# A change to a kernel

A Trainium2 kernel in raw Bass. Each change is traced through the code before it is run; then its result is given, and at the end why.

## The inputs

From the reference program:

~~~python
kernel_name = 'mk_perceiver_d2_seqx_r4_09e98b'
~~~

The reference program's inputs, by name, type and shape:

~~~text
x: float32 [8, 64, 256]
ctx_1024: float32 [8, 1024, 256]
fside_Bx16xSxS2_0: float32 [8, 16, 64, 1024]
L0_xattn_Wq: float32 [256, 256]
L0_xattn_Wk: float32 [256, 256]
L0_xattn_Wv: float32 [256, 256]
L0_xattn_Wo: float32 [256, 256]
L0_xattn_W1: float32 [1024, 256]
L0_xattn_b1: float32 [1024]
L0_xattn_W2: float32 [256, 1024]
L0_xattn_b2: float32 [256]
L0_xattn_g1: float32 [256]
L0_xattn_be1: float32 [256]
L0_xattn_g2: float32 [256]
L0_xattn_be2: float32 [256]
L0_attn_Ww: float32 [256, 256]
L0_attn_Wr: float32 [256, 256]
L0_attn_decay: float32 [4]
L0_attn_log_alpha: float32 [4]
L0_ffn_Wg: float32 [8, 256, 1024]
L0_ffn_Wu: float32 [8, 256, 1024]
L0_ffn_Wd: float32 [8, 1024, 256]
L1_xattn_Wq: float32 [256, 1024]
L1_xattn_Wkv: float32 [256, 2048]
L1_xattn_Wout: float32 [1024, 256]
L1_xattn_bout: float32 [256]
L1_attn_W_qkv: float32 [768, 256]
L1_attn_W_proj: float32 [256, 256]
L1_attn_b_proj: float32 [256]
L1_attn_ln_gamma: float32 [256]
L1_attn_ln_beta: float32 [256]
L1_attn_spatial_centers: float32 [256, 2]
L1_ffn_Wr: float32 [8, 256]
L1_ffn_br: float32 [8]
L1_ffn_W1: float32 [8, 1024, 256]
L1_ffn_b1: float32 [8, 1024]
L1_ffn_W2: float32 [8, 256, 1024]
L1_ffn_b2: float32 [8, 256]
~~~

## The kernel

This version passes the check below. Parts that the changes do not touch are left out, as marked.

~~~python
import numpy as np
import concourse.bass as bass
from concourse import mybir
from concourse.alu_op_type import AluOpType as ALU
F32 = mybir.dt.float32
F32R = mybir.dt.float32r
ACT = mybir.ActivationFunctionType
AX = mybir.AxisListType
P = 128
B, S, D = 8, 64, 256
TOK = B * S
NT = TOK // P
KC = D // P
KEYS = 1024
KT = KEYS // P
H, DK = 16, 16
FF, FC = 1024, 8
NEXP = 8
MH, MD = 4, 64
LEVELS = 6
XH, XD = 16, 64
GRP, GI = 8, 8
GM = KEYS // S
EPS = 1e-5
BIG = 1e30
def const_layout():
    p = np.arange(P)[:, None]
    c = np.arange(P)[None, :]
    c8 = np.arange(8)[None, :]
    i, j = c, p
    same = (i // S) == (j // S)
    parts = {
        "ident": (p == c),
        "head8": (p // DK == c8),
        "pair32": (p // 64 == np.arange(32)[None, :] // DK),
        "pick64": (p % 64 == np.arange(64)[None, :]),
        "half2": ((p % 32) // DK == np.arange(2)[None, :]),
        "group": np.where(p % GI == c % GI, 0.0, -BIG),
        "upper": same & (i > j),
        "dist": np.where(same & (i > j), i - j, 0),
        "low0": same & (p % 2 == 1) & (c == p - 1),
        "first": np.broadcast_to(8.0 - c8, (P, 8)),
        "rowsel": np.concatenate([np.broadcast_to(p == e, (P, P)) for e in range(NEXP)], 1),
    }
    for k in range(LEVELS):
        s = 2 ** k
        parts[f"up{k}"] = (i // (2 * s) == j // (2 * s)) & (i // s % 2 == 1) & (j // s % 2 == 0)
    at, where, cols = 0, {}, []
    for name, a in parts.items():
        a = np.asarray(a, np.float32)
        where[name] = (at, at + a.shape[1])
        at += a.shape[1]
        cols.append(a)
    return where, np.concatenate(cols, 1)
CONST_AT, CONST = const_layout()
NVEC = 8
V_B2, V_G2, V_BE2, V_BOUT, V_BPROJ, V_LNG, V_LNB, V_RBR = range(NVEC)
class Chain:
    def __init__(self, eng, sem):
        self.eng, self.sem, self.base, self.n = eng, sem, 0, 0
    def add(self, ins):
        self.n += 1
        return ins.then_inc(self.sem, 1)
    def sync(self):
        self.eng.wait_ge(self.sem, self.base + self.n)
    def step(self, ins):
        self.add(ins)
        self.sync()
    def enter(self, i, per):
        self.before, self.per = self.base + self.n, per
        self.base, self.n = i * per + self.before, 0
    def leave(self, times):
        assert self.n == self.per, self.n
        self.base, self.n = self.before + times * self.per, 0
def perceiver(nc, A, out):
    sems = {}
    def sem(name):
        if name not in sems:
            sems[name] = nc.alloc_semaphore(name)
        return sems[name]
    def sb(name, *shape):
        return nc.alloc_sbuf_tensor(name, [P, *shape], F32)
# ... lines 83 to 88 left out
    aT = sb("aT", KC, TOK)
# ... lines 90 to 93 left out
    xnT_h = nc.alloc_sbuf_tensor("xnT_h", [P, KC, TOK], F32R)
    xnT_l = nc.alloc_sbuf_tensor("xnT_l", [P, KC, TOK], F32R)
    arena_base = nc.sbuf_base
    arena = sb("arena", 36000)
    PS = nc.alloc_psum_tensor("PS", [P, 8, 512], F32)
    def C(name):
        a, b = CONST_AT[name]
        return consts[:, a:b]
    class Carve:
        def __init__(self, at=0):
            self.at = at
        def __call__(self, *shape):
            n = int(np.prod(shape))
            v = arena[:, self.at:self.at + n]
            self.at += n
            assert self.at <= 36000, self.at
            if len(shape) == 1:
                return v
            names = "abcd"[:len(shape)]
            return v.rearrange(f"p ({' '.join(names)}) -> p {' '.join(names)}",
                               **{k: s for k, s in zip(names[1:], shape[1:])})
    def carve_r(carve, name, *shape):
        t = nc.alloc_sbuf_tensor_at(name, [P, *shape], F32R, offset=arena_base + 4 * carve.at)
        carve.at += int(np.prod(shape))
        assert carve.at <= 36000, carve.at
        return t
    def wide(ap):
        return ap.bitcast(F32)
    def bank(n, k=1):
        return PS[:, n:n + k, :].rearrange("p a b -> p (a b)")
    def bcast(ap, axis, shape):
        return ap.unsqueeze(axis).to_broadcast([ap.shape[0], *shape])
    def settle(eng, name):
        eng.sem_inc(sem(f"waited_{name}"), 1)
    stats = small[:, 0:24].rearrange("p (t s) -> p t s", t=NT)
    mv = small[:, 24:32].rearrange("p (t s) -> p t s", t=NT)
# ... lines 130 to 136 left out
    pT = ca(4, KT, P)
    rsum0, nmax0, rinv0 = ca(8), ca(8), ca(4)
    ca.at = after_w
    ring = ca(8, KEYS)
    ctxT0 = hT[:].rearrange("p a b -> p (a b)")[:, 0:KC * KEYS].rearrange("p (k n) -> p k n", k=KC)
    v0 = hT[:].rearrange("p a b -> p (a b)")[:, KC * KEYS:].rearrange("p (k n) -> p k n", k=KT)
    ctx_h, ctx_l = carve_r(ca, "ctx_h", KC, KEYS), carve_r(ca, "ctx_l", KC, KEYS)
    kT_h, kT_l = carve_r(ca, "kT_h", KC, KEYS), carve_r(ca, "kT_l", KC, KEYS)
    qz_h, qz_l = carve_r(ca, "qz_h", KC, 8, S), carve_r(ca, "qz_l", KC, 8, S)
    q_h, q_l = carve_r(ca, "q_h", KC, TOK), carve_r(ca, "q_l", KC, TOK)
    wk_h, wk_l = carve_r(ca, "wk_h", KC, D), carve_r(ca, "wk_l", KC, D)
# ... lines 148 to 150 left out
    rdiag = ca(4, 32)
    osel, osel2 = ca(S), ca(S)
# ... lines 153 to 155 left out
    MT, IT, T, TT, CT, X = (cb(MH, NT, P) for _ in range(6))
# ... lines 157 to 160 left out
    CW = 6 * P
# ... lines 162 to 168 left out
    U = cd(KC, XH, TOK)
# ... lines 170 to 210 left out
    def ln_act(act, k):
        act.wait_ge(sem("ln_var"), k)
        act.activation(std, var_eps, ACT.Sqrt).then_inc(sem("ln_std"), 1)
    def tr_pe(pe, k, src, b0=0):
        pe.wait_ge(sem("tr_src"), k)
        for kc in range(KC):
            for t in range(NT):
                last = pe.transpose(PS[:, b0 + kc, t * P:(t + 1) * P],
                                    src[:, t, kc * P:(kc + 1) * P], C("ident"))
            last.then_inc(sem("tr_ps"), 1)
    def tr_dve(dve, k, dst, b0=0, affine=None):
        dve.wait_ge(sem("tr_ps"), 2 * k - 1)
        if affine:
            dve.tensor_scalar(dst[:, 0], bank(b0), cols[:, 0:1], cols[:, 2:3], ALU.mult,
                              ALU.add).then_inc(sem("tr_sb"), 1)
        else:
            dve.tensor_copy(dst[:, 0], bank(b0)).then_inc(sem("tr_sb"), 1)
    def tr_act(act, k, dst, b0=0, affine=None):
        act.wait_ge(sem("tr_ps"), 2 * k)
        if affine:
            act.activation(dst[:, 1], bank(b0 + 1), ACT.Identity, scale=cols[:, 1:2],
                           bias=cols[:, 3:4]).then_inc(sem("tr_sb"), 1)
        else:
            act.copy(dst[:, 1], bank(b0 + 1)).then_inc(sem("tr_sb"), 1)
    def split_act(act, k, b0=0):
        act.wait_ge(sem("tr_ps"), 2 * k)
        for kc in range(KC):
            act.copy(xnT_h[:, kc], bank(b0 + kc)).then_inc(sem("tr_h"), 1)
    def split_dve(dve, n, b0=0):
        for kc in range(KC):
            dve.wait_ge(sem("tr_h"), 2 * n + kc - 1)
            dve.tensor_tensor(xnT_l[:, kc], bank(b0 + kc), wide(xnT_h[:, kc]), ALU.subtract)\
               .then_inc(sem("tr_l"), 1)
    def mm3(pe, out, a, b, start=True, stop=True):
        pe.matmul(out, a[0], b[0], start=start, stop=False)
        pe.matmul(out, a[0], b[1], start=False, stop=False)
        return pe.matmul(out, a[1], b[0], start=False, stop=stop)
    def tok_mm(pe, lhsT, rhs, b0, s, n=D):
        kk = lhsT.shape[1]
        for t in range(NT):
            for k in range(kk):
                last = pe.matmul(PS[:, b0 + t // 2, (t % 2) * D:(t % 2) * D + n],
                                 lhsT[:, k, t * P:(t + 1) * P], rhs[:, k, 0:n],
                                 start=k == 0, stop=k == kk - 1)
            if t % 2:
                last.then_inc(s, 1)
    def two(ap, i):
        return ap[:, 2 * i:2 * i + 2, :].rearrange("p a b -> p (a b)")
    def vec(i):
        return bcast(vecs[:, i, :], 1, (2, D))
    def pair(ap, i):
        return ap[:, 2 * i:2 * i + 2, :]
    def bankpair(b):
        return PS[:, b, :].rearrange("p (a b) -> p a b", a=2)
    with nc.Block() as block:
        @block.sync
        def _(sp):
            sp.dma_start(x_tok[:], A["x"].rearrange("(t p) d -> p t d", p=P)).then_inc(sem("in_x"), 16)
            sp.dma_start(consts[:], A["consts"]).then_inc(sem("in_const"), 16)
            def w_in(dst, src, s):
                sp.dma_start(dst, src.rearrange("(k p) n -> p k n", p=P)).then_inc(sem(s), 16)
# ... lines 272 to 274 left out
            with sp.Fori(0, B) as b:
                sp.wait_ge(sem("a_cl"), b * 2 + 1)
                settle(sp, "sp")
                sp.dma_start(ctxT0, A["ctxT"][bass.ds(b, 1)].rearrange("a (k p) n -> p (a k) n", p=P))\
                  .then_inc(sem("a_ctx_in"), 16)
                for u in range(8):
                    sp.wait_ge(sem("a_tps"), b * 16 + 2 * u + 3)
                    settle(sp, "sp")
                    sp.dma_start(ring[:, u, :],
                                 A["bias"][bass.ds(b, 1), 2 * u:2 * u + 2].rearrange("a h q k -> (a h q) k"))\
                      .then_inc(sem(f"a_bias_in{u}"), 16)
            sp.wait_ge(sem("a_ot"), 2 * B + 1)
            w_in(wo0, A["wo0"], "in_wo0")
            w_in(w1_0, A["w1_0"], "in_w12")
# ... lines 289 to 333 left out
        def _(pe):
            pe.sem_inc(sem("a_tps"), 16)
            for e2 in range(2):
                pe.sem_inc(sem(f"f_wfree{e2}"), 1)
            pe.sem_inc(sem("d_sim"), 1)
            pe.sem_inc(sem("d_w"), 1)
            pe.sem_inc(sem("c_dn"), 4)
            pe.sem_inc(sem("f_dn"), 4)
            pe.wait_ge(sem("in_const"), 16)
            tr_pe(pe, 1, xn_tok)
            pe.wait_ge(sem("in_wq0"), 16)
            pe.wait_ge(sem("tr_sb"), 2)
            for mo in range(KC):
                for ki in range(KC):
                    last = pe.matmul(bank(2 + mo), wq0[:, ki, mo * P:(mo + 1) * P], xnT[:, ki],
                                     start=ki == 0, stop=ki == KC - 1)
                last.then_inc(sem("a_qps"), 1)
            def keys(b):
                pe.wait_ge(sem("a_cl"), b * 2 + 3)
                for n in range(4):
                    mo, half = n // 2, n % 2
                    if n < 2:
                        pe.wait_ge(sem(f"a_tev{n}"), (b - 1) * 8 + 7)
                    else:
                        pe.wait_ge(sem("a_kl"), b * 4 + n - 1)
                    for ki in range(KC):
                        w, c = slice(mo * P, (mo + 1) * P), slice(half * 512, (half + 1) * 512)
                        last = mm3(pe, bank(4 + half), (wk_h[:, ki, w], wk_l[:, ki, w]),
                                   (ctx_h[:, ki, c], ctx_l[:, ki, c]), ki == 0, ki == KC - 1)
                    last.then_inc(sem("a_kps"), 1)
            def batch(b, last_batch=False):
                def scores(u):
                    if u % 4 == 0:
                        pe.wait_ge(sem("a_kl"), b * 4 + (2 if u < 4 else 4))
                    pe.wait_ge(sem("a_z"), b * 8 + u + 1)
                    kc, j = u // 4, u % 4
                    q = [t[:, kc, 2 * j:2 * j + 2, :].rearrange("p a b -> p (a b)") for t in (qz_h, qz_l)]
                    for half in range(2):
                        c = slice(half * 512, (half + 1) * 512)
                        last = mm3(pe, bank(2 * (u % 2) + half), q, (kT_h[:, kc, c], kT_l[:, kc, c]))
                    last.then_inc(sem("a_s"), 1)
                def transposes(u):
                    pe.wait_ge(sem("a_exp"), b * 8 + u + 1)
                    for g in range(2):
                        if u == 0:
                            pe.wait_ge(sem("a_vev"), b * 4 + 3 + g)
                        elif u == 6 and not last_batch:
                            pe.wait_ge(sem("a_kl"), b * 4 + 7 + g)
                        else:
                            pe.wait_ge(sem(f"a_tev{g}"), b * 8 + u + 1)
                        for c in range(4):
                            last = pe.transpose(PS[:, 4 + g, c * P:(c + 1) * P],
                                                ring[:, u, (4 * g + c) * P:(4 * g + c + 1) * P], C("ident"))
                        last.then_inc(sem("a_tps"), 1)
                def weighted(kc):
                    for g in range(2):
                        pe.wait_ge(sem(f"a_tev{g}"), b * 8 + 4 * kc + 5)
                    pe.wait_ge(sem("a_ot"), b * 2 + kc + 1)
                    for kt in range(KT):
                        for j in range(4):
                            pe.matmul(PS[32 * j:32 * j + 32, 6, 0:P],
                                      v0[:, kt, kc * P + 32 * j:kc * P + 32 * j + 32],
                                      pT[:, j, kt, :], start=kt == 0, stop=kt == KT - 1)
                    pe.wait_ge(sem("a_rl"), b * 2 + kc + 1)
                    for j in range(4):
                        last = pe.matmul(PS[32 * j:32 * j + 32, 7, 0:S], rdiag[:, j, :], C("pick64"),
                                         start=True, stop=True)
                    last.then_inc(sem("a_pv"), 1)
                pe.wait_ge(sem("a_qz"), b + 1)
                scores(0)
                scores(1)
                pe.wait_ge(sem("a_kl"), b * 4 + 4)
                for n in range(4):
                    if n < 2:
                        pe.wait_ge(sem(f"a_tev{n}"), b * 8 + 1)
                    else:
                        pe.wait_ge(sem("a_vev"), b * 4 + n - 1)
                    for kt in (2 * n, 2 * n + 1):
                        for ki in range(KC):
                            c = slice(kt * P, (kt + 1) * P)
                            last = mm3(pe, PS[:, 4 + n % 2, (kt % 2) * D:(kt % 2 + 1) * D],
                                       (ctx_h[:, ki, c], ctx_l[:, ki, c]), (wv_h[:, ki], wv_l[:, ki]),
                                       ki == 0, ki == KC - 1)
                    last.then_inc(sem("a_vps"), 1)
                for u in range(2, 8):
                    scores(u)
                    transposes(u - 2)
                    if u == 5:
                        weighted(0)
                if not last_batch:
                    keys(b + 1)
                transposes(6)
                transposes(7)
                weighted(1)
            pe.wait_ge(sem("a_wkv"), 2)
            pe.wait_ge(sem("a_cl"), 3)
            for n in range(4):
                if n >= 2:
                    pe.wait_ge(sem("a_kl"), n - 1)
                for ki in range(KC):
                    w, c = slice((n // 2) * P, (n // 2 + 1) * P), slice((n % 2) * 512, (n % 2 + 1) * 512)
                    last = mm3(pe, bank(4 + n % 2), (wk_h[:, ki, w], wk_l[:, ki, w]),
                               (ctx_h[:, ki, c], ctx_l[:, ki, c]), ki == 0, ki == KC - 1)
                last.then_inc(sem("a_kps"), 1)
            with pe.Fori(0, B - 1) as b:
                batch(b)
            batch(B - 1, last_batch=True)
            pe.wait_ge(sem("in_wo0"), 16)
            pe.wait_ge(sem("a_ot"), 2 * B + 1)
            tok_mm(pe, aT, wo0, 0, sem("a2_o"))
            tr_pe(pe, 2, tmp_tok, 4)
            pe.wait_ge(sem("in_w12"), 32)
            pe.wait_ge(sem("tr_sb"), 4)
            for c in range(FC):
# ... lines 448 to 461 left out
            for h in range(MH):
                r = slice(64 * (h % 2), 64 * (h % 2) + 64)
                for t in range(NT):
                    wk_t = wkT[r, h // 2, 2 * t:2 * t + 2, :].rearrange("p a b -> p (a b)")
# ... lines 466 to 513 left out
                def down(s):
                    pe.wait_ge(sem("c_hl"), i * 16 + s + 1)
                    for t in range(NT):
                        tk = slice(t * P, (t + 1) * P)
                        last = mm3(pe, PS[:, 4 + t, 0:D], (h_h[:, s % 4, tk], h_l[:, s % 4, tk]),
                                   (w_h[:, s % 4, 4 * P:], w_l[:, s % 4, 4 * P:]), False, False)
                    last.then_inc(sem("c_dn"), 1)
# ... lines 521 to 541 left out
            def q_mm(c):
                if c >= 2:
                    pe.wait_ge(sem("d_qa"), c - 1)
                    pe.wait_ge(sem("d_qd"), c - 1)
                for ki in range(KC):
                    last = pe.matmul(bank(c % 2), wq1[:, ki, c * P:(c + 1) * P], xnT[:, ki],
                                     start=ki == 0, stop=ki == KC - 1)
                last.then_inc(sem("d_q"), 1)
            q_mm(0)
            for c in range(FC):
# ... lines 552 to 555 left out
                for h2 in range(2):
                    for dc in range(KC):
                        if c:
                            pe.wait_ge(sem(f"d_ue{dc}"), 2 * (c - 1) + h2 + 1)
                        pe.matmul(bank(2 + 2 * h2 + dc), wkT1[:, c, dc * P:(dc + 1) * P],
                                  qz1[:, c % 2, h2, :], start=True, stop=True).then_inc(sem(f"d_u{dc}"), 1)
            with pe.Fori(0, B) as b:
                pe.wait_ge(sem("d_ctxT"), b * 16 + 16)
# ... lines 564 to 652 left out
            for e in range(NEXP):
# ... lines 654 to 656 left out
                pe.matmul(bank(e % 2), consts[0:NEXP, a + e * P:a + (e + 1) * P], ohT[0:NEXP],
                          start=True, stop=True).then_inc(sem("f_sel"), 1)
            pe.wait_ge(sem("f_ch"), NEXP)
            for t in range(NT):
                pe.matmul(PS[:, 4 + t, 0:D], ohT[0:NEXP, t * P:(t + 1) * P], b2f[0:NEXP],
                          start=True, stop=False)
            with pe.Fori(0, NEXP // 2) as i:
                def down(s):
                    pe.wait_ge(sem("f_hd"), i * 16 + s + 5)
                    for t in range(NT):
                        last = pe.matmul(PS[:, 4 + t, 0:D], hT[:, s % 4, t * P:(t + 1) * P],
                                         wf2[s // 8][:, s % 8, :], start=False, stop=False)
                    last.then_inc(sem("f_dn"), 1)
                    if s % 8 == 7:
                        pe.drain().then_inc(sem(f"f_wfree{s // 8}"), 1)
# ... lines 672 to 683 left out
                down(15)
            for t in range(NT):
                last = pe.matmul(PS[:, 4 + t, 0:D], zero8[0:NEXP], b2f[0:NEXP], start=False, stop=True)
            last.then_inc(sem("f_done"), 1)
        @block.scalar
        def _(act):
            act.sem_inc(sem("a_tev1"), 1)
            ln_act(act, 1)
            tr_act(act, 1, xnT)
            for mo in range(KC):
                act.wait_ge(sem("a_qps"), mo + 1)
                act.mul(qT0[:, mo], bank(2 + mo), DK ** -0.5).then_inc(sem("a_qsb"), 1)
            for mo in range(KC):
                act.wait_ge(sem("a_qsb"), mo + 1)
                act.copy(q_h[:, mo], qT0[:, mo]).then_inc(sem("a_qh"), 1)
            act.wait_ge(sem("in_wkv0"), 32)
            act.copy(wk_h[:], wk0).then_inc(sem("a_wkvh"), 1)
            act.copy(wv_h[:], wv0).then_inc(sem("a_wkvh"), 1)
            def context(b, ki):
                act.wait_ge(sem("a_ctx_in"), b * 16 + 16)
                act.copy(ctx_h[:, ki], ctxT0[:, ki]).then_inc(sem("a_ch"), 1)
            def keys(b):
                for n in range(4):
                    act.wait_ge(sem("a_kps"), b * 4 + n + 1)
                    act.copy(kT_h[:, n // 2, (n % 2) * 512:(n % 2 + 1) * 512], bank(4 + n % 2))\
                       .then_inc(sem("a_kh"), 1)
            def batch(b, last_batch=False):
                def exps(u):
                    act.wait_ge(sem("a_z"), b * 8 + u + 3)
                    act.activation(ring[:, u, :], ring[:, u, :], ACT.Exp, bias=nmax0[:, u:u + 1], scale=-1.0,
                                   accum_out=rsum0[:, u:u + 1]).then_inc(sem("a_exp"), 1)
                def evac(u):
                    act.wait_ge(sem("a_tps"), b * 16 + 2 * u + 18)
                    act.copy(pT[:, u % 4, 4:8, :].rearrange("p a b -> p (a b)"), bank(5))\
                       .then_inc(sem("a_tev1"), 1)
                exps(0)
                exps(1)
                for n in range(4):
                    act.wait_ge(sem("a_vps"), b * 4 + n + 1)
                    act.copy(v0[:, 2 * n:2 * n + 2, :].rearrange("p a b -> p (a b)"), bank(4 + n % 2))\
                       .then_inc(sem("a_vev"), 1)
                for u in range(2, 8):
                    exps(u)
                    evac(u - 2)
                    if not last_batch and u in (4, 5):
                        context(b + 1, u - 4)
                if not last_batch:
                    keys(b + 1)
                evac(6)
                evac(7)
            context(0, 0)
            context(0, 1)
            keys(0)
            with act.Fori(0, B - 1) as b:
                batch(b)
            batch(B - 1, last_batch=True)
            ln_act(act, 2)
            act.wait_ge(sem("in_vecs"), 32)
            tr_act(act, 2, xnT, 4, affine=True)
            for c in range(FC):
                act.wait_ge(sem("a2_h"), c + 1)
# ... lines 745 to 749 left out
            for i in range(2):
                act.wait_ge(sem("b_v"), i + 1)
                act.copy(two(vb, i), bank(2 + i)).then_inc(sem("b_vsb"), 1)
            act.wait_ge(sem("b_ss"), 1)
            act.activation(rinvB, ssq, ACT.Sqrt).then_inc(sem("b_norm"), 1)
# ... lines 755 to 768 left out
            for k in range(1, LEVELS):
                for h in range(MH):
                    act.wait_ge(sem("b_x"), 4 * (k - 1) + h + 1)
                    act.copy(X[:, h].rearrange("p a b -> p (a b)"), bank(h)).then_inc(sem("b_xsb"), 1)
            for i in range(2):
                act.wait_ge(sem("b_vn"), i + 1)
                act.copy(two(vnew, i), bank(4 + i)).then_inc(sem("b_vnsb"), 1)
            tr_act(act, 5, aT)
            ln_act(act, 5)
            def weights(i, s):
                if s % 8 == 0:
                    act.wait_ge(sem(f"c_w{s // 8 % 2}"), (i + s // 16) * 16 + 16)
                act.wait_ge(sem("c_dn"), i * 16 + s + 1)
                act.copy(w_h[:, s % 4, :], stage[s // 8 % 2][:, s % 8, :]).then_inc(sem("c_wh"), 1)
            def experts(i, last_two=False):
                for s in range(16):
                    act.wait_ge(sem("c_g"), i * 16 + s + 1)
                    act.activation(sg[:, s % 2, :], bank(s % 2), ACT.Silu).then_inc(sem("c_sg"), 1)
                    if not (last_two and s >= 14):
                        weights(i, s + 2)
                    act.wait_ge(sem("c_hd"), i * 16 + s + 3)
                    act.wait_ge(sem("c_dn"), i * 16 + s + 1)
                    act.copy(h_h[:, s % 4, :], hm[:, s % 2, :]).then_inc(sem("c_hh"), 1)
            weights(0, 0)
            weights(0, 1)
# ... lines 794 to 799 left out
            for c in range(FC):
# ... lines 801 to 807 left out
                for h2 in range(2):
                    act.wait_ge(sem("d_u1"), 2 * c + h2 + 1)
                    act.copy(U[:, 1, 2 * c + h2, :], bank(3 + 2 * h2)).then_inc(sem("d_ue1"), 1)
            with act.Fori(0, B) as b:
                for hf in range(2):
                    act.wait_ge(sem("d_z"), b * 2 + hf + 1)
                    act.activation(Z[:, hf], Z[:, hf], ACT.Exp).then_inc(sem("d_e"), 1)
                for hf in range(2):
                    act.wait_ge(sem("d_t"), b * 2 + hf + 1)
                    act.copy(PTx[:, hf].rearrange("p a b -> p (a b)"), bank(2 + hf)).then_inc(sem("d_te"), 1)
                for hf in range(2):
                    act.wait_ge(sem("d_w"), b * 4 + hf * 2 + 3)
# ... lines 820 to 822 left out
            for c in range(FC):
                act.wait_ge(sem("d_o"), c + 1)
                act.copy(hT[:, c, :], bank(c % 2)).then_inc(sem("d_oe"), 1)
            ln_act(act, 7)
            tr_act(act, 8, xnT)
            for mo in range(KC):
                act.wait_ge(sem("e_qk"), mo + 1)
                act.mul(qTe[:, mo, :], bank(2 + mo), DK ** -0.5).then_inc(sem("e_qsb"), 1)
            for i in range(2):
                act.wait_ge(sem("e_v"), i + 1)
                act.copy(two(ve, i), bank(6 + i)).then_inc(sem("e_qsb"), 1)
            for n in range(2 * NT):
                act.wait_ge(sem("e_z"), n + 1)
                v = Ze[:, n // 2, 8 * (n % 2):8 * (n % 2) + 8, :]
                act.activation(v, v, ACT.Exp).then_inc(sem("e_e"), 1)
            for n in range(4 * NT):
                act.wait_ge(sem("e_t"), n + 1)
                act.copy(PzT[:, n // 4 % 2, 4 * (n % 4):4 * (n % 4) + 4, :].rearrange("p a b -> p (a b)"),
                         bank(n % 4)).then_inc(sem("e_te"), 1)
            tr_act(act, 9, aT)
            ln_act(act, 8)
            ln_act(act, 9)
            tr_act(act, 10, xnT)
            act.wait_ge(sem("f_oht"), 1)
            act.copy(ohT[0:NEXP], PS[0:NEXP, 3, :]).then_inc(sem("f_ohs"), 1)
            for e in range(NEXP):
                act.wait_ge(sem("f_sel"), e + 1)
                act.copy(chosen[:, e, :], bank(e % 2)).then_inc(sem("f_ch"), 1)
            with act.Fori(0, NEXP // 2) as i:
                for s in range(16):
                    if s % 8 == 0:
# ... lines 854 to 856 left out
                    act.activation(rel[:, s % 2, :], bank(s % 4), ACT.Relu, bias=bf1[s // 8][:, s % 8:s % 8 + 1])\
                       .then_inc(sem("f_rel"), 1)
        @block.vector
        def _(dve):
            ch = Chain(dve, sem("dve_own"))
            dve.sem_inc(sem("a_z"), 2)
            dve.sem_inc(sem("a_tev0"), 1)
            dve.sem_inc(sem("a_ot"), 1)
            dve.sem_inc(sem("c_hd"), 2)
            dve.sem_inc(sem("a_cl"), 1)
            dve.sem_inc(sem("c_wl"), 16)
            dve.sem_inc(sem("f_hd"), 4)
            dve.memset(zero8, 0.0).then_inc(sem("c_zero"), 1)
            dve.wait_ge(sem("in_x"), 16)
            ln_dve(dve, ch, 1, x_tok, xn_tok).then_inc(sem("tr_src"), 1)
            tr_dve(dve, 1, xnT)
            def context(b, ki):
                dve.wait_ge(sem("a_ch"), b * 2 + ki + 1)
                dve.tensor_tensor(ctx_l[:, ki], ctxT0[:, ki], wide(ctx_h[:, ki]), ALU.subtract)\
                   .then_inc(sem("a_cl"), 1)
            def keys(b):
                for n in range(4):
                    c = slice((n % 2) * 512, (n % 2 + 1) * 512)
                    dve.wait_ge(sem("a_kh"), b * 4 + n + 1)
                    dve.tensor_tensor(kT_l[:, n // 2, c], bank(4 + n % 2), wide(kT_h[:, n // 2, c]), ALU.subtract)\
                       .then_inc(sem("a_kl"), 1)
            def queries(b, ch):
                n = 0
                for part, z in ((q_h, qz_h), (q_l, qz_l)):
                    for kc in range(KC):
                        last = dve.tensor_tensor(z[:, kc], bcast(wide(part[:, kc, bass.ds(b * S, S)]), 1, (8, S)),
                                                 bcast(C("head8"), 2, (8, S)), ALU.mult)
                        n += 1
                        if n < 4:
                            ch.add(last)
                last.then_inc(sem("a_qz"), 1)
            def batch(b, last_batch=False):
                def scores(u):
                    dve.wait_ge(sem("a_s"), b * 8 + u + 1)
                    dve.wait_ge(sem(f"a_bias_in{u}"), b * 16 + 16)
                    if not last_batch:
                        settle(dve, "dve")
                    dve.tensor_tensor_reduce(out=ring[:, u, :], in0=bank(2 * (u % 2), 2), in1=ring[:, u, :],
                                             scale=-1.0, scalar=3e38, op0=ALU.add, op1=ALU.min,
                                             accum_out=nmax0[:, u:u + 1]).then_inc(sem("a_z"), 1)
                def evac(u):
                    dve.wait_ge(sem("a_tps"), b * 16 + 2 * u + 17)
                    dve.tensor_copy(pT[:, u % 4, 0:4, :].rearrange("p a b -> p (a b)"), bank(4))\
                       .then_inc(sem("a_tev0"), 1)
                def inverse(kc):
                    dve.wait_ge(sem("a_exp"), b * 8 + 4 * kc + 4)
                    ch.step(dve.reciprocal(rinv0, rsum0[:, 4 * kc:4 * kc + 4]))
                    dve.tensor_tensor(rdiag, bcast(rinv0, 2, (4, 32)), bcast(C("pair32"), 1, (4, 32)),
                                      ALU.mult).then_inc(sem("a_rl"), 1)
                def outputs(kc):
                    dve.wait_ge(sem("a_pv"), b * 2 + kc + 1)
                    ch.step(dve.tensor_scalar(osel, PS[:, 6, 0:S], C("half2")[:, 0:1], None, ALU.mult))
                    ch.step(dve.scalar_tensor_tensor(osel2, PS[:, 6, S:2 * S], C("half2")[:, 1:2], osel,
                                                     ALU.mult, ALU.add))
                    dve.tensor_tensor(aT[:, kc, bass.ds(b * S, S)], osel2, PS[:, 7, 0:S], ALU.mult)\
                       .then_inc(sem("a_ot"), 1)
                scores(0)
                scores(1)
                for u in range(2, 8):
                    scores(u)
                    evac(u - 2)
                    if not last_batch and u in (4, 5):
                        context(b + 1, u - 4)
                    if u == 5:
                        inverse(0)
                    if u == 6:
                        outputs(0)
                if not last_batch:
                    queries(b + 1, ch)
                    keys(b + 1)
                evac(6)
                evac(7)
                inverse(1)
                outputs(1)
            for mo in range(KC):
                dve.wait_ge(sem("a_qh"), mo + 1)
                ch.add(dve.tensor_tensor(q_l[:, mo], qT0[:, mo], wide(q_h[:, mo]), ALU.subtract))
            dve.wait_ge(sem("a_wkvh"), 2)
            dve.tensor_tensor(wk_l[:], wk0, wide(wk_h[:]), ALU.subtract).then_inc(sem("a_wkv"), 1)
            dve.tensor_tensor(wv_l[:], wv0, wide(wv_h[:]), ALU.subtract).then_inc(sem("a_wkv"), 1)
            context(0, 0)
            context(0, 1)
            ch.sync()
            dve.wait_ge(sem("in_const"), 16)
            queries(0, ch)
            keys(0)
            with dve.Fori(0, B - 1) as b:
                ch.enter(b, 9)
                batch(b)
                ch.leave(B - 1)
            batch(B - 1, last_batch=True)
            for i in range(2):
                dve.wait_ge(sem("a2_o"), i + 1)
                ch.add(dve.tensor_tensor(two(y_tok, i), bank(i), two(xn_tok, i), ALU.add))
            ch.sync()
            ln_dve(dve, ch, 2, y_tok, tmp_tok).then_inc(sem("tr_src"), 1)
            dve.wait_ge(sem("in_vecs"), 32)
            tr_dve(dve, 2, xnT, 4, affine=True)
            for i in range(2):
                dve.wait_ge(sem("a2_y"), i + 1)
# ... lines 962 to 967 left out
            for i in range(2):
                ch.add(dve.tensor_tensor(pair(y_tok, i), pair(y_tok, i), vec(V_G2), ALU.mult))
            ch.sync()
            for i in range(2):
# ... lines 972 to 1001 left out
            for h in range(MH):
# ... lines 1003 to 1010 left out
                ch.step(dve.tensor_tensor(TT[:, h], tiles(C("ident")), TT[:, h], ALU.subtract))
                dve.tensor_tensor(CT[:, h], MT[:, h], tiles(C("up1")), ALU.mult).then_inc(sem("b_ct"), 1)
            for k in range(1, LEVELS):
                for h in range(MH):
# ... lines 1015 to 1017 left out
                    if k == LEVELS - 1:
                        dve.tensor_tensor(TT[:, h], TT[:, h], new_tt, ALU.subtract).then_inc(sem("b_inv"), 1)
                        continue
                    ch.add(dve.tensor_tensor(TT[:, h], TT[:, h], new_tt, ALU.subtract))
# ... lines 1022 to 1041 left out
            def weights(i, s):
                dve.wait_ge(sem("c_wh"), i * 16 + s + 1)
                dve.tensor_tensor(w_l[:, s % 4, :], stage[s // 8 % 2][:, s % 8, :], wide(w_h[:, s % 4, :]),
                                  ALU.subtract).then_inc(sem("c_wl"), 1)
            def experts(i, last_two=False):
                for s in range(16):
                    dve.wait_ge(sem("c_sg"), i * 16 + s + 1)
                    dve.wait_ge(sem("c_u"), i * 16 + s + 1)
                    dve.tensor_tensor(hm[:, s % 2, :], bank(2 + s % 2), sg[:, s % 2, :], ALU.mult)\
                       .then_inc(sem("c_hd"), 1)
                    if not (last_two and s >= 14):
                        weights(i, s + 2)
                    dve.wait_ge(sem("c_hh"), i * 16 + s + 1)
                    dve.tensor_tensor(h_l[:, s % 4, :], hm[:, s % 2, :], wide(h_h[:, s % 4, :]), ALU.subtract)\
                       .then_inc(sem("c_hl"), 1)
# ... lines 1057 to 1119 left out
            for kc in range(KC):
                dve.wait_ge(sem("e_qk"), 3 + kc)
                dve.tensor_tensor(kTz[:, kc], bcast(bank(4 + kc), 1, (8, TOK)), bcast(C("head8"), 2, (8, TOK)),
                                  ALU.mult).then_inc(sem("e_ksb"), 1)
            ch.step(dve.memset(Pz[:], 0.0))
            for n in range(2 * NT):
# ... lines 1126 to 1166 left out
            ch.step(dve.tensor_tensor(eq8, eq8, bcast(C("first"), 1, (NT, NEXP)), ALU.mult))
            ch.step(dve.reduce_max(top, eq8, axis=AX.X))
            dve.tensor_tensor(oh8, eq8, bcast(top, 2, (NT, NEXP)), ALU.is_equal).then_inc(sem("f_oh"), 1)
            dve.wait_ge(sem("f_ch"), NEXP)
            with dve.Fori(0, NEXP // 2) as i:
# ... lines 1172 to 1182 left out
def kernel(**inputs):
# ... lines 1184 to 1216 left out
    for k, v in arrays.items():
        v = np.ascontiguousarray(v)
        sent[f"in_{k}"] = v
        A[k] = nc.dram_tensor(f"in_{k}", v.shape, mybir.dt.from_np(v.dtype), kind="ExternalInput").ap()
    out = nc.dram_tensor("out", (TOK, D), F32, kind="ExternalOutput").ap()
# ... lines 1222 to 1225 left out
~~~

## The check

Each version is built for the chip and then run in the instruction-level simulator with its race detector on. The run must end, and the outputs must be finite and agree with the reference within bounds. A version can fail by a data race, a semaphore race, a deadlock, NaN or inf, wrong values, a read of memory that it has not written, or a refusal by the build. The simulator fills memory that was never written with NaN and refuses most reads of bytes that still belong to an earlier tile.

## Change 1, to the kernel above

~~~diff
--- before.py
+++ after.py
@@ -55,6 +55,10 @@
 CONST_AT, CONST = const_layout()
 NVEC = 8
 V_B2, V_G2, V_BE2, V_BOUT, V_BPROJ, V_LNG, V_LNB, V_RBR = range(NVEC)
+TILES = [("V", n) for n in range(4)] + [("T", u, g) for u in range(6) for g in range(2)]
+TILES += [("K", n) for n in range(4)] + [("T", u, g) for u in (6, 7) for g in range(2)]
+def tile_bank(*tile):
+    return 4 + TILES.index(tile) % 3
 class Chain:
     def __init__(self, eng, sem):
         self.eng, self.sem, self.base, self.n = eng, sem, 0, 0
@@ -348,23 +352,46 @@
                     last = pe.matmul(bank(2 + mo), wq0[:, ki, mo * P:(mo + 1) * P], xnT[:, ki],
                                      start=ki == 0, stop=ki == KC - 1)
                 last.then_inc(sem("a_qps"), 1)
-            def keys(b):
+            def tile_free(b, *tile, keys=True):
+                at = TILES.index(tile)
+                back = 3
+                while not keys and TILES[at - back][0] == "K":
+                    back += 3
+                old, ob = TILES[at - back], b if at >= back else b - 1
+                if old[0] == "V":
+                    pe.wait_ge(sem("a_vev"), ob * 4 + old[1] + 1)
+                elif old[0] == "K":
+                    pe.wait_ge(sem("a_kl"), (ob + 1) * 4 + old[1] + 1)
+                else:
+                    pe.wait_ge(sem(f"a_tev{old[2]}"), ob * 8 + old[1] + 3)
+            def keys(b, free=lambda n: None):
                 pe.wait_ge(sem("a_cl"), b * 2 + 3)
                 for n in range(4):
-                    mo, half = n // 2, n % 2
-                    if n < 2:
-                        pe.wait_ge(sem(f"a_tev{n}"), (b - 1) * 8 + 7)
-                    else:
-                        pe.wait_ge(sem("a_kl"), b * 4 + n - 1)
+                    free(n)
                     for ki in range(KC):
-                        w, c = slice(mo * P, (mo + 1) * P), slice(half * 512, (half + 1) * 512)
-                        last = mm3(pe, bank(4 + half), (wk_h[:, ki, w], wk_l[:, ki, w]),
+                        w, c = slice((n // 2) * P, (n // 2 + 1) * P), slice((n % 2) * 512, (n % 2 + 1) * 512)
+                        last = mm3(pe, bank(tile_bank("K", n)), (wk_h[:, ki, w], wk_l[:, ki, w]),
                                    (ctx_h[:, ki, c], ctx_l[:, ki, c]), ki == 0, ki == KC - 1)
                     last.then_inc(sem("a_kps"), 1)
-            def batch(b, last_batch=False):
+            def weighted(b, kc):
+                for g in range(2):
+                    pe.wait_ge(sem(f"a_tev{g}"), b * 8 + 4 * kc + 6)
+                pe.wait_ge(sem("a_ot"), b * 2 + kc + 1)
+                for kt in range(KT):
+                    for j in range(4):
+                        pe.matmul(PS[32 * j:32 * j + 32, 7, 0:P],
+                                  v0[:, kt, kc * P + 32 * j:kc * P + 32 * j + 32],
+                                  pT[:, j, kt, :], start=kt == 0, stop=kt == KT - 1)
+                pe.wait_ge(sem("a_rl"), b * 2 + kc + 1)
+                for j in range(4):
+                    last = pe.matmul(PS[32 * j:32 * j + 32, 7, P:P + S], rdiag[:, j, :], C("pick64"),
+                                     start=True, stop=True)
+                last.then_inc(sem("a_pv"), 1)
+            def batch(b, first=False, last_batch=False):
                 def scores(u):
                     if u % 4 == 0:
                         pe.wait_ge(sem("a_kl"), b * 4 + (2 if u < 4 else 4))
+                        pe.wait_ge(sem("a_qz"), b * 4 + (2 if u < 4 else 4))
                     pe.wait_ge(sem("a_z"), b * 8 + u + 1)
                     kc, j = u // 4, u % 4
                     q = [t[:, kc, 2 * j:2 * j + 2, :].rearrange("p a b -> p (a b)") for t in (qz_h, qz_l)]
@@ -375,43 +402,24 @@
                 def transposes(u):
                     pe.wait_ge(sem("a_exp"), b * 8 + u + 1)
                     for g in range(2):
-                        if u == 0:
-                            pe.wait_ge(sem("a_vev"), b * 4 + 3 + g)
-                        elif u == 6 and not last_batch:
-                            pe.wait_ge(sem("a_kl"), b * 4 + 7 + g)
-                        else:
-                            pe.wait_ge(sem(f"a_tev{g}"), b * 8 + u + 1)
+                        tile_free(b, "T", u, g, keys=not last_batch)
+                        n = tile_bank("T", u, g)
                         for c in range(4):
-                            last = pe.transpose(PS[:, 4 + g, c * P:(c + 1) * P],
+                            last = pe.transpose(PS[:, n, c * P:(c + 1) * P],
                                                 ring[:, u, (4 * g + c) * P:(4 * g + c + 1) * P], C("ident"))
                         last.then_inc(sem("a_tps"), 1)
-                def weighted(kc):
-                    for g in range(2):
-                        pe.wait_ge(sem(f"a_tev{g}"), b * 8 + 4 * kc + 5)
-                    pe.wait_ge(sem("a_ot"), b * 2 + kc + 1)
-                    for kt in range(KT):
-                        for j in range(4):
-                            pe.matmul(PS[32 * j:32 * j + 32, 6, 0:P],
-                                      v0[:, kt, kc * P + 32 * j:kc * P + 32 * j + 32],
-                                      pT[:, j, kt, :], start=kt == 0, stop=kt == KT - 1)
-                    pe.wait_ge(sem("a_rl"), b * 2 + kc + 1)
-                    for j in range(4):
-                        last = pe.matmul(PS[32 * j:32 * j + 32, 7, 0:S], rdiag[:, j, :], C("pick64"),
-                                         start=True, stop=True)
-                    last.then_inc(sem("a_pv"), 1)
-                pe.wait_ge(sem("a_qz"), b + 1)
                 scores(0)
                 scores(1)
+                if not first:
+                    weighted(b - 1, 1)
                 pe.wait_ge(sem("a_kl"), b * 4 + 4)
                 for n in range(4):
-                    if n < 2:
-                        pe.wait_ge(sem(f"a_tev{n}"), b * 8 + 1)
-                    else:
-                        pe.wait_ge(sem("a_vev"), b * 4 + n - 1)
+                    if not (first and n < 3):
+                        tile_free(b, "V", n)
                     for kt in (2 * n, 2 * n + 1):
                         for ki in range(KC):
                             c = slice(kt * P, (kt + 1) * P)
-                            last = mm3(pe, PS[:, 4 + n % 2, (kt % 2) * D:(kt % 2 + 1) * D],
+                            last = mm3(pe, PS[:, tile_bank("V", n), (kt % 2) * D:(kt % 2 + 1) * D],
                                        (ctx_h[:, ki, c], ctx_l[:, ki, c]), (wv_h[:, ki], wv_l[:, ki]),
                                        ki == 0, ki == KC - 1)
                     last.then_inc(sem("a_vps"), 1)
@@ -419,25 +427,21 @@
                     scores(u)
                     transposes(u - 2)
                     if u == 5:
-                        weighted(0)
+                        weighted(b, 0)
                 if not last_batch:
-                    keys(b + 1)
+                    keys(b + 1, lambda n: tile_free(b, "K", n))
                 transposes(6)
                 transposes(7)
-                weighted(1)
             pe.wait_ge(sem("a_wkv"), 2)
-            pe.wait_ge(sem("a_cl"), 3)
-            for n in range(4):
-                if n >= 2:
-                    pe.wait_ge(sem("a_kl"), n - 1)
-                for ki in range(KC):
-                    w, c = slice((n // 2) * P, (n // 2 + 1) * P), slice((n % 2) * 512, (n % 2 + 1) * 512)
-                    last = mm3(pe, bank(4 + n % 2), (wk_h[:, ki, w], wk_l[:, ki, w]),
-                               (ctx_h[:, ki, c], ctx_l[:, ki, c]), ki == 0, ki == KC - 1)
-                last.then_inc(sem("a_kps"), 1)
-            with pe.Fori(0, B - 1) as b:
+            def first_free(n):
+                if n == 3:
+                    pe.wait_ge(sem("a_kl"), 1)
+            keys(0, first_free)
+            batch(0, first=True)
+            with pe.Fori(1, B - 1) as b:
                 batch(b)
             batch(B - 1, last_batch=True)
+            weighted(B - 1, 1)
             pe.wait_ge(sem("in_wo0"), 16)
             pe.wait_ge(sem("a_ot"), 2 * B + 1)
             tok_mm(pe, aT, wo0, 0, sem("a2_o"))
@@ -687,7 +691,7 @@
             last.then_inc(sem("f_done"), 1)
         @block.scalar
         def _(act):
-            act.sem_inc(sem("a_tev1"), 1)
+            act.sem_inc(sem("a_tev1"), 2)
             ln_act(act, 1)
             tr_act(act, 1, xnT)
             for mo in range(KC):
@@ -705,7 +709,7 @@
             def keys(b):
                 for n in range(4):
                     act.wait_ge(sem("a_kps"), b * 4 + n + 1)
-                    act.copy(kT_h[:, n // 2, (n % 2) * 512:(n % 2 + 1) * 512], bank(4 + n % 2))\
+                    act.copy(kT_h[:, n // 2, (n % 2) * 512:(n % 2 + 1) * 512], bank(tile_bank("K", n)))\
                        .then_inc(sem("a_kh"), 1)
             def batch(b, last_batch=False):
                 def exps(u):
@@ -714,17 +718,17 @@
                                    accum_out=rsum0[:, u:u + 1]).then_inc(sem("a_exp"), 1)
                 def evac(u):
                     act.wait_ge(sem("a_tps"), b * 16 + 2 * u + 18)
-                    act.copy(pT[:, u % 4, 4:8, :].rearrange("p a b -> p (a b)"), bank(5))\
+                    act.copy(pT[:, u % 4, 4:8, :].rearrange("p a b -> p (a b)"), bank(tile_bank("T", u, 1)))\
                        .then_inc(sem("a_tev1"), 1)
                 exps(0)
                 exps(1)
                 for n in range(4):
                     act.wait_ge(sem("a_vps"), b * 4 + n + 1)
-                    act.copy(v0[:, 2 * n:2 * n + 2, :].rearrange("p a b -> p (a b)"), bank(4 + n % 2))\
+                    act.copy(v0[:, 2 * n:2 * n + 2, :].rearrange("p a b -> p (a b)"), bank(tile_bank("V", n)))\
                        .then_inc(sem("a_vev"), 1)
                 for u in range(2, 8):
+                    evac(u - 2)
                     exps(u)
-                    evac(u - 2)
                     if not last_batch and u in (4, 5):
                         context(b + 1, u - 4)
                 if not last_batch:
@@ -734,7 +738,8 @@
             context(0, 0)
             context(0, 1)
             keys(0)
-            with act.Fori(0, B - 1) as b:
+            batch(0)
+            with act.Fori(1, B - 1) as b:
                 batch(b)
             batch(B - 1, last_batch=True)
             ln_act(act, 2)
@@ -860,7 +865,7 @@
         def _(dve):
             ch = Chain(dve, sem("dve_own"))
             dve.sem_inc(sem("a_z"), 2)
-            dve.sem_inc(sem("a_tev0"), 1)
+            dve.sem_inc(sem("a_tev0"), 2)
             dve.sem_inc(sem("a_ot"), 1)
             dve.sem_inc(sem("c_hd"), 2)
             dve.sem_inc(sem("a_cl"), 1)
@@ -874,23 +879,30 @@
                 dve.wait_ge(sem("a_ch"), b * 2 + ki + 1)
                 dve.tensor_tensor(ctx_l[:, ki], ctxT0[:, ki], wide(ctx_h[:, ki]), ALU.subtract)\
                    .then_inc(sem("a_cl"), 1)
-            def keys(b):
+            def keys(b, also=lambda n: None):
                 for n in range(4):
                     c = slice((n % 2) * 512, (n % 2 + 1) * 512)
                     dve.wait_ge(sem("a_kh"), b * 4 + n + 1)
-                    dve.tensor_tensor(kT_l[:, n // 2, c], bank(4 + n % 2), wide(kT_h[:, n // 2, c]), ALU.subtract)\
-                       .then_inc(sem("a_kl"), 1)
-            def queries(b, ch):
-                n = 0
-                for part, z in ((q_h, qz_h), (q_l, qz_l)):
-                    for kc in range(KC):
-                        last = dve.tensor_tensor(z[:, kc], bcast(wide(part[:, kc, bass.ds(b * S, S)]), 1, (8, S)),
-                                                 bcast(C("head8"), 2, (8, S)), ALU.mult)
-                        n += 1
-                        if n < 4:
-                            ch.add(last)
-                last.then_inc(sem("a_qz"), 1)
-            def batch(b, last_batch=False):
+                    dve.tensor_tensor(kT_l[:, n // 2, c], bank(tile_bank("K", n)), wide(kT_h[:, n // 2, c]),
+                                      ALU.subtract).then_inc(sem("a_kl"), 1)
+                    also(n)
+            def queries(b, n):
+                part, z = ((q_h, qz_h), (q_l, qz_l))[n % 2]
+                dve.tensor_tensor(z[:, n // 2], bcast(wide(part[:, n // 2, bass.ds(b * S, S)]), 1, (8, S)),
+                                  bcast(C("head8"), 2, (8, S)), ALU.mult).then_inc(sem("a_qz"), 1)
+            def inverse(b, kc):
+                dve.wait_ge(sem("a_exp"), b * 8 + 4 * kc + 4)
+                ch.step(dve.reciprocal(rinv0, rsum0[:, 4 * kc:4 * kc + 4]))
+                dve.tensor_tensor(rdiag, bcast(rinv0, 2, (4, 32)), bcast(C("pair32"), 1, (4, 32)),
+                                  ALU.mult).then_inc(sem("a_rl"), 1)
+            def outputs(b, kc):
+                dve.wait_ge(sem("a_pv"), b * 2 + kc + 1)
+                ch.step(dve.tensor_scalar(osel, PS[:, 7, 0:S], C("half2")[:, 0:1], None, ALU.mult))
+                ch.step(dve.scalar_tensor_tensor(osel2, PS[:, 7, S:2 * S], C("half2")[:, 1:2], osel,
+                                                 ALU.mult, ALU.add))
+                dve.tensor_tensor(aT[:, kc, bass.ds(b * S, S)], osel2, PS[:, 7, P:P + S], ALU.mult)\
+                   .then_inc(sem("a_ot"), 1)
+            def batch(b, first=False, last_batch=False):
                 def scores(u):
                     dve.wait_ge(sem("a_s"), b * 8 + u + 1)
                     dve.wait_ge(sem(f"a_bias_in{u}"), b * 16 + 16)
@@ -901,38 +913,26 @@
                                              accum_out=nmax0[:, u:u + 1]).then_inc(sem("a_z"), 1)
                 def evac(u):
                     dve.wait_ge(sem("a_tps"), b * 16 + 2 * u + 17)
-                    dve.tensor_copy(pT[:, u % 4, 0:4, :].rearrange("p a b -> p (a b)"), bank(4))\
+                    dve.tensor_copy(pT[:, u % 4, 0:4, :].rearrange("p a b -> p (a b)"), bank(tile_bank("T", u, 0)))\
                        .then_inc(sem("a_tev0"), 1)
-                def inverse(kc):
-                    dve.wait_ge(sem("a_exp"), b * 8 + 4 * kc + 4)
-                    ch.step(dve.reciprocal(rinv0, rsum0[:, 4 * kc:4 * kc + 4]))
-                    dve.tensor_tensor(rdiag, bcast(rinv0, 2, (4, 32)), bcast(C("pair32"), 1, (4, 32)),
-                                      ALU.mult).then_inc(sem("a_rl"), 1)
-                def outputs(kc):
-                    dve.wait_ge(sem("a_pv"), b * 2 + kc + 1)
-                    ch.step(dve.tensor_scalar(osel, PS[:, 6, 0:S], C("half2")[:, 0:1], None, ALU.mult))
-                    ch.step(dve.scalar_tensor_tensor(osel2, PS[:, 6, S:2 * S], C("half2")[:, 1:2], osel,
-                                                     ALU.mult, ALU.add))
-                    dve.tensor_tensor(aT[:, kc, bass.ds(b * S, S)], osel2, PS[:, 7, 0:S], ALU.mult)\
-                       .then_inc(sem("a_ot"), 1)
                 scores(0)
                 scores(1)
+                if not first:
+                    inverse(b - 1, 1)
+                    outputs(b - 1, 1)
                 for u in range(2, 8):
                     scores(u)
                     evac(u - 2)
                     if not last_batch and u in (4, 5):
                         context(b + 1, u - 4)
                     if u == 5:
-                        inverse(0)
+                        inverse(b, 0)
                     if u == 6:
-                        outputs(0)
+                        outputs(b, 0)
                 if not last_batch:
-                    queries(b + 1, ch)
-                    keys(b + 1)
+                    keys(b + 1, lambda n: queries(b + 1, n))
                 evac(6)
                 evac(7)
-                inverse(1)
-                outputs(1)
             for mo in range(KC):
                 dve.wait_ge(sem("a_qh"), mo + 1)
                 ch.add(dve.tensor_tensor(q_l[:, mo], qT0[:, mo], wide(q_h[:, mo]), ALU.subtract))
@@ -943,13 +943,15 @@
             context(0, 1)
             ch.sync()
             dve.wait_ge(sem("in_const"), 16)
-            queries(0, ch)
-            keys(0)
-            with dve.Fori(0, B - 1) as b:
-                ch.enter(b, 9)
+            keys(0, lambda n: queries(0, n))
+            batch(0, first=True)
+            with dve.Fori(1, B - 1) as b:
+                ch.enter(b - 1, 6)
                 batch(b)
-                ch.leave(B - 1)
+                ch.leave(B - 2)
             batch(B - 1, last_batch=True)
+            inverse(B - 1, 1)
+            outputs(B - 1, 1)
             for i in range(2):
                 dve.wait_ge(sem("a2_o"), i + 1)
                 ch.add(dve.tensor_tensor(two(y_tok, i), bank(i), two(xn_tok, i), ALU.add))
~~~

### Trace

1. The hunks, in order.
- A module-level `TILES` of 24 entries: V0-V3 at 0-3, T0-T5 (two halves each) at 4-15, K0-K3 at 16-19, T6-T7 at 20-23. `tile_bank` gives bank 4, 5 or 6.
- PE: new `tile_free`. `keys` takes a `free` hook, `weighted(b, kc)` uses bank 7 alone, and `a_qz` is waited on in fours.
- PE: `weighted(b - 1, 1)` moves behind scores 0 and 1 of batch b. Batch 0 is unrolled, and the loop is `Fori(1, B - 1)`.
- ACT: `a_tev1` starts at 2, the banks change, `evac(u - 2)` precedes `exps(u)`, and batch 0 is unrolled.
- DVE: `a_tev0` starts at 2. `queries(b, n)` follows each key piece, `inverse` and `outputs` of half 1 are deferred, and the chain has 6 per trip.

2. Does the ring match PE's issue order? PE issues V0-V3, then `scores(u)` with `transposes(u - 2)` for u = 2..7 (T0-T5), then `keys(b + 1)`, T6, T7. That is the list. Since 24 % 3 = 0, banks continue evenly from batch to batch.

3. `a_tev` counts: start 2, so after evac(u) of batch b the value is 8b+u+3, which is what `ob * 8 + old[1] + 3` asks. `a_vev` after Vn is 4b+n+1. `a_kl` after Kn of keys(b+1) is 4(b+1)+n+1. All three formulas agree with the producers.

4. Each tile's predecessor, batch 1:
- V0 (0) looks at index -3, T(6,1) of batch 0, `a_tev1` >= 9. V1 looks at T(7,0), `a_tev0` >= 10; V2 at T(7,1); V3 at V0.
- T(0,0) looks at V1, T(0,1) at V2, T(1,0) at V3, T(1,1) at T(0,0).
- K0 (16) looks at 13, T(4,1). K1 looks at T(5,0), K2 at T(5,1), K3 at K0.
- T(6,0) looks at K1, T(6,1) at K2, T(7,0) at K3, T(7,1) at T(6,0).

Every predecessor is the last user of the same bank.

5. Last batch, without keys: T(6,0) goes 17, then 14, T(5,0). T(6,1) goes 18, then 15, T(5,1). T(7,0) goes 19, 16, then 13, T(4,1). Steps stay multiples of 3, so the bank is right and no K count that never comes is awaited.

6. Start: do the unguarded tiles collide? keys(0) uses banks 5, 6, 4, 5; earlier PE work used banks 0-3. K3 waits `a_kl` >= 1, when DVE has finished K0, itself after ACT's copy. V0-V2 of batch 0 skip `tile_free`, but `pe.wait_ge(sem("a_kl"), b * 4 + 4)` stands in front and covers all four K tiles.

7. Can ACT and DVE hit one bank together? The Trainium skill's PSUM page makes any two engines on one bank and quadrant an error, reads included. T(u,0) and T(u,1) are adjacent in the ring, hence in different banks. For one K tile DVE reads after `a_kh`, while ACT goes to the next bank. K3 shares bank 5 with K0 but is written after K0's `a_kl`. No overlap is left.

8. Bank 7 now holds both the weighted sum (columns 0-127) and the rdiag product (128-191). Does rdiag's `start=True` destroy the sum? Per the skill's PSUM page, such a matmul clears written-bits over the bank and quadrants, not data. The kt loop is finished before rdiag is issued, and the next `weighted` begins with its own start. Nothing accumulates on cleared bits; DVE reads the kept data.

9. Bank 7 reuse: weighted(b-1,1) waits `a_ot` >= 2b, and outputs(b-1,0) brings it to 1+2(b-1)+1 = 2b. weighted(b,0) waits 2b+1, given by outputs(b-1,1). `a_rl` and `a_pv` follow the same alternating order, so `rdiag`, `rinv0`, `osel`, `osel2` are rewritten only after the earlier round came through `a_pv`.

10. What does deferring weighted(b-1,1) expose?
- `pT`: evac(0) of b overwrites slot 0, but waits on T0's `a_tps`, issued after the deferred matmuls; the skill says matmuls complete in program order.
- `v0`: ACT rewrites it after `a_vps` of V, which also follows them.
- `rsum0[:, 4:8]`: exps(4) of b rewrites column 4 after `a_z` of scores(4), which DVE issues after `ch.step` on the reciprocal. Exps 0 and 1 touch columns 0 and 1 only.
- The wait `b * 8 + 4 * kc + 6` with kc=1 in batch b-1 is 8(b-1)+10, evac(7). With kc=0 it is evac(3).

11. Queries: n = 0, 1 write the high and low parts for kc 0, n = 2, 3 for kc 1. scores(0) waits `a_qz` >= 4b+2 and scores(4) waits 4b+4. Overwriting `qz` in keys(b+1) follows DVE's `a_s` wait for scores(7), so PE is done reading. For batch 0, `ch.sync()` covers `q_l` and the `a_qh` waits cover `q_h`.

12. Deadlock by the ACT swap? evac(u-2) needs T(u-2), which PE issues after scores(u). scores(u) needs `a_z` of scores(u-2), and T(u-2) needs exps(u-2), already issued. T(u-2,1) needs DVE's evac(u-3), done after DVE scores(u-1). No wait reaches forward to exps(u). Context at u = 4: DVE waits `a_ch` after scores(4) and evac(2), and ACT needs exactly those and T2. This closes.

13. Deadlock at the batch seam? DVE runs scores 0 and 1 of b, inverse, then outputs, waiting `a_pv`. PE runs scores 0 and 1, then weighted, waiting `a_tev` of evac(7) and `a_rl`, both earlier in DVE's and ACT's order. The sync queue's last bias waits 16b+17, T(0,0) of batch b, needed only before scores(7). No cycle there either.

14. Chain: one trip has inverse 1, outputs 2, twice, so 6, as `ch.enter(b - 1, 6)` states. Trips 1..B-2 number 6 = B-2, matching `ch.leave(B - 2)`. First and last batches are outside the loop, with constant bases. `ch` is a closure over the outer name, defined earlier.

15. Afterwards `tr_pe(pe, 2, tmp_tok, 4)` writes banks 4 and 5. ACT read T(6,1) from bank 4, but weighted(B-1,1) waited for `a_tev1` of evac(7). `a_ot` ends at 2B+1, as the sync and PE waits expect. Operands stay legal: each DVE instruction in `outputs` has one PSUM tensor. The bodies left out in `ln_dve` and `kernel` are not touched.

16. No fault was found. The riskiest new access is weighted(b-1,1) reading `pT` and `v0` inside the next batch; it closes through `a_tps` and `a_vps`, raised by later PE instructions. The remaining risk is a count or builder detail not visible here. The forecast is a pass.

Verdict before the run: it passes the check (chance of passing: 90 in 100).

### Result

The version passed the check.

## Why change 1 passed

A near version deadlocked:

~~~text
DeadlockException: Deadlock detected!
simulate(): machine quiescent with 36 timeline(s) still parked — deadlock:
  core 0 I-1252: parked on SemWait { wait: SyncWait { sync_type: semaphore, id: 148, ant_name: Some("a_kl"), wait_mode: sem_ge_imm, wait_value: Some(36), wait_reg: None }, receive_overhead_ns: 29 }
  core 0 I-166: parked on SemWait { wait: SyncWait { sync_type: semaphore, id: 116, ant_name: Some("a_ot"), wait_mode: sem_ge_imm, wait_value: Some(17), wait_reg: None }, receive_overhead_ns: 0 }
[cut]
~~~

From that version to this one:

~~~diff
--- before.py
+++ after.py
@@ -353,7 +353,10 @@
                                      start=ki == 0, stop=ki == KC - 1)
                 last.then_inc(sem("a_qps"), 1)
-            def tile_free(b, *tile):
+            def tile_free(b, *tile, keys=True):
                 at = TILES.index(tile)
-                old, ob = TILES[at - 3], b if at >= 3 else b - 1
+                back = 3
+                while not keys and TILES[at - back][0] == "K":
+                    back += 3
+                old, ob = TILES[at - back], b if at >= back else b - 1
                 if old[0] == "V":
                     pe.wait_ge(sem("a_vev"), ob * 4 + old[1] + 1)
@@ -400,8 +403,5 @@
                     pe.wait_ge(sem("a_exp"), b * 8 + u + 1)
                     for g in range(2):
-                        if u == 6 and last_batch:
-                            pe.wait_ge(sem(f"a_tev{g}"), b * 8 + 8)
-                        else:
-                            tile_free(b, "T", u, g)
+                        tile_free(b, "T", u, g, keys=not last_batch)
                         n = tile_bank("T", u, g)
                         for c in range(4):
~~~

The place most easily broken is the last batch, b = 7, which skips `keys(b + 1)`. `a_kl` then ends at 8 × 4 = 32, because `keys` runs for batches 0 to 7 with four increments each.

In the near version only T(6, g) had a special wait; T(7, 0) went through plain `tile_free`. Its index is 22, so `TILES[at - 3]` is K3, and the wait was (7 + 1) × 4 + 3 + 1 = 36. The message prints that value on `a_kl`, parked at I-1252. The parked wait for 17 on `a_ot`, likely the sync queue's, follows: DVE stops in `evac(7)`, whose wait on `a_tps` needs T(7, 0), and never reaches the last `outputs`.

In this version `while not keys and TILES[at - back][0] == "K":` steps back past the tiles that are not issued. T(7, 0) goes 22, 19, 16, 13 to T(4, 1) and waits for `a_tev1` >= 7 × 8 + 4 + 3 = 63. T(6, 0) and T(6, 1) reach T(5, 0) and T(5, 1). Multiples of 3 keep the bank, so the true last user is awaited. The rule, from the code and the message, is that a wait's value must be reached by increments that are issued.

On a chip. No chip run of this version is shown, and a pass in the simulator leaves that open.

The trace in hindsight. The forecast was right. Step 5 decided it: it walked 19, 16, 13 for T(7, 0) and said that "no K count that never comes is awaited".

Step 12 is false in "ACT needs exactly those and T2": ACT's `context` also waits `a_ctx_in` for b * 16 + 16, a load by the sync queue. Step 13 is false in "needed only before scores(7)": the next context load stands behind that bias wait in the sync queue, and `context(b + 1, 0)` at u = 4 needs it. The wait for 16b + 17 is met by T(0, 0), issued after scores(2), so no cycle forms.

The pass settles in the simulator the doubts about the batch seam and the chain count of 6.

To carry over. When slots in a ring find their predecessor from a fixed list, walk the last trip with its skipped entries removed, and compare every wait value with the increments actually issued.
